# A change to a kernel

A Trainium2 kernel in raw Bass. Each change is traced through the code before it is run; then its result is given, and at the end why.

## The inputs

The reference program's inputs, by name, type and shape:

~~~text
x: float32 [6250, 256]
src: int32 [100000]
dst: int32 [100000]
edge_attr_256: float32 [100000, 256]
edge_attr_64: float32 [100000, 64]
edge_weight: float32 [100000]
L0_gnn_W: float32 [256, 256]
L0_gnn_att_src: float32 [4, 64]
L0_gnn_att_dst: float32 [4, 64]
L0_gnn_bias: float32 [256]
L0_gnn_prelu_a: float32 [1]
L1_gnn_W1: float32 [256, 256]
L1_gnn_b1: float32 [256]
L1_gnn_W2: float32 [256, 256]
L1_gnn_b2: float32 [256]
L1_gnn_gamma: float32 [256]
L1_gnn_beta: float32 [256]
L2_gnn_W: float32 [256, 256]
L2_gnn_b: float32 [256]
L3_gnn_Wq: float32 [256, 256]
L3_gnn_bq: float32 [256]
L3_gnn_Wk: float32 [256, 256]
L3_gnn_bk: float32 [256]
L3_gnn_Wv: float32 [256, 256]
L3_gnn_bv: float32 [256]
L3_gnn_We: float32 [64, 32]
L3_gnn_be: float32 [32]
L3_gnn_Wo: float32 [256, 256]
L3_gnn_bo: float32 [256]
L3_gnn_ln1_g: float32 [256]
L3_gnn_ln1_b: float32 [256]
L3_gnn_ln2_g: float32 [256]
L3_gnn_ln2_b: float32 [256]
L3_gnn_W1: float32 [256, 1024]
L3_gnn_b1: float32 [1024]
L3_gnn_W2: float32 [1024, 256]
L3_gnn_b2: float32 [256]
L3_gnn_alpha: float32 [1]
L3_gnn_beta: float32 [1]
~~~

## The kernel

This version passes the check below. Parts that the changes do not touch are left out, as marked.

~~~python
import numpy as np
from contextlib import ExitStack, contextmanager
import concourse.bass as bass
from concourse import mybir
F32 = mybir.dt.float32
I32 = mybir.dt.int32
BF16 = mybir.dt.bfloat16
ALU = mybir.AluOpType
ACT = mybir.ActivationFunctionType
AX = mybir.AxisListType
P = 128
N = 6250
E = 100000
D = 256
NODE_TILES = -(-N // P)
# ... lines 16 to 18 left out
SPARE_ROW = NODE_TILES * P
GROUP = 4
RING = 4
STEPS = -(-(EDGE_TILES + NODE_TILES - 1) // (GROUP * RING)) * GROUP * RING
PASSES = STEPS // (GROUP * RING)
SEL_TILES = 7
IDX_ROWS = SEL_TILES * P
EA_TILES = STEPS - (NODE_TILES - 1)
# ... lines 27 to 36 left out
    def sem(name):
        held.append(nc.alloc_semaphore(name=name))
        return held[-1]
# ... lines 40 to 43 left out
class Chain:
    def __init__(self, eng, sem, base=0):
        self.eng, self.sem, self.base, self.n = eng, sem, base, 0
    def tick(self, ins):
        ins.then_inc(self.sem, 1)
        self.n += 1
        return ins
    def wait(self):
        self.eng.wait_ge(self.sem, self.base + self.n)
    def then(self, ins):
        self.tick(ins)
        self.wait()
def long_loop(eng, start, end):
    return eng.bass.Fori(start, end, engines=bass.OrderedEngineSet([eng.engine]), hint_back_edge=True)
# ... lines 58 to 66 left out
def wait_if_any(eng, sem, count):
    if not isinstance(count, int) or count > 0:
        eng.wait_ge(sem, count)
def one_ahead(eng, nc, table, top, ahead, now, depth=1):
    def one_pass(it, last):
        steps = None
        if table is not None:
            steps = load_indices(nc, eng, table, it * (RING * GROUP), RING * GROUP, top)
        for q in range(RING):
# ... lines 76 to 79 left out
            now(it, q, steps)
# ... lines 81 to 86 left out
def load_indices(nc, eng, row, at, count, top):
    _, values = nc.values_load_multi_w_load_instructions(
        row[0:1, bass.ds(at, count)], engines=[eng.engine], min_val=0, max_val=top,
        skip_runtime_bounds_check_because="step tables are built in range by prepare()")
# ... lines 91 to 93 left out
def allocate(nc, ctx):
    k = Shared()
    def sb(name, shape, dt=F32):
        return ctx.enter_context(nc.sbuf_tensor(name, shape, dt))
    def dram(name, shape, dt=F32):
        return nc.dram_tensor(name, shape, dt, kind="Internal").ap()
    k.lane = sb("lane", [P, 1])
    k.iota = sb("iota", [P, P])
    k.ident = sb("ident", [P, P])
    k.src_idx = sb("src_idx", [P, STEPS], I32)
# ... lines 104 to 106 left out
    k.weight = sb("weight", [P, STEPS])
    k.first_gap = sb("first_gap", [P, STEPS], BF16)
    k.last_gap = sb("last_gap", [P, STEPS], BF16)
# ... lines 110 to 115 stand in the diff
    k.rows_dloc = dram("rows_dloc", (STEPS, P), BF16)
    k.rows_stop = dram("rows_stop", (STEPS, P + 1))
    k.rows_link = dram("rows_link", (4, STEPS))
# ... lines 119 to 132 left out
def staged(stages, unrolled=False):
    def loop(eng):
        def one_pass(it):
            for b in range(PAIRS):
                for lag, run in stages:
                    if b >= lag:
                        if not (isinstance(it, int) and it == NODE_PASSES):
                            run(it, b - lag)
                    elif not (isinstance(it, int) and it == 0):
# ... lines 142 to 152 left out
def transpose_pair(pe, psum_bank, rows, ident, halves=2):
    for t in range(2):
        for h in range(halves):
            at = (t * halves + h) * P
            ins = pe.transpose(psum_bank[:, at:at + P], rows[:, t, h * P:(h + 1) * P], ident)
    return ins
def prepare(nc, k, src, dst, weight, gcn_bias, x_cols, w, att_src, att_dst, bias):
    with ExitStack() as ctx:
        def sb(name, shape, dt=F32):
            return ctx.enter_context(nc.sbuf_tensor(name, shape, dt))
        sem = ctx.enter_context(semaphores(nc))
        raw = sb("p_raw", [P, 2, SEL_TILES, P], I32)
# ... lines 165 to 167 left out
        step_i32 = sb("p_step_i32", [P, STEPS], I32)
        lane_i32 = sb("p_lane_i32", [P, 1], I32)
        step = sb("p_step", [P, STEPS])
        ones = sb("p_ones", [P, P])
        bound = sb("p_bound", [P, NODE_TILES])
        below = sb("p_below", [P, SEL_TILES, NODE_TILES])
        last = sb("p_last", [NODE_TILES, 1])
        left = sb("p_left", [NODE_TILES, STEPS])
        jrow = sb("p_jrow", [P, STEPS])
        irow = sb("p_irow", [P, STEPS])
        jcol = sb("p_jcol", [P, SEL_TILES])
        lanes = sb("p_lanes", [P, SEL_TILES])
        select = spare[:, 0:SEL_TILES * STEPS].rearrange("p (c s) -> p c s", c=SEL_TILES)
# ... lines 181 to 186 left out
        zero = sb("p_zero", [P, D])
        bias_row = sb("p_bias", [P, D])
        key = sb("p_key", [P, STEPS + 1])
# ... lines 190 to 195 stand in the diff
        link = sb("p_link", [1, 4, STEPS])
        ps = k.psum
        iotas, loaded, dve_done = sem("p_iotas"), sem("p_loaded"), sem("p_dve")
# ... lines 199 to 226 left out
        def tiles_near(lo, hi):
            return range(max(0, lo - (NODE_TILES - 1)) // P, min(hi - 1, EA_TILES - 1) // P + 1)
        block = ctx.enter_context(nc.Block())
        NOPEN = NODE_TILES - 1
# ... lines 231 to 279 left out
        def _(act):
            act.dma_start(bias_row[:], gcn_bias.partition_broadcast(P)).then_inc(bias_landed, 16)
            act.wait_ge(bias_landed, 16)
            for half in k.gcn[1].rearrange("(h t p) d -> h p t d", h=2, p=P):
                act.dma_start(half, bias_row[:].unsqueeze(1).to_broadcast([P, NT // 2, D])).then_inc(table_out, 16)
            act.wait_ge(zeroed, 1)
            for table in k.gcn[2:]:
                for half in table.rearrange("(h t p) d -> h p t d", h=2, p=P):
                    act.dma_start(half, zero[:].unsqueeze(1).to_broadcast([P, NT // 2, D])).then_inc(table_out, 16)
            act.wait_ge(table_out, 16 * 2 * (len(k.gcn) - 1))
        @block.vector
        def _(dve):
# ... lines 292 to 304 left out
            ch.wait()
# ... lines 306 to 312 left out
            ch.wait()
            for a in range(2):
                ch.tick(dve.tensor_scalar(pick[:, a, :], ones[:], lane_is[:, a:a + 1], None, ALU.mult))
            ch.tick(dve.tensor_scalar(pick[:, 2, :], k.iota[:], 1.0, k.lane[:, 0:1], ALU.add, ALU.is_equal))
            ch.tick(dve.tensor_scalar(pick[:, 3, :], k.iota[:], float(P - 1), lane_is[:, 0:1], ALU.is_equal, ALU.mult))
            ch.tick(dve.tensor_scalar(k.anti[:], k.iota[:], k.lane[:, 0:1], float(P - 1), ALU.add, ALU.is_equal))
# ... lines 319 to 325 left out
            ch.then(dve.tensor_tensor(last[:], ps[0:NODE_TILES, 0, 0:1], k.lane[0:NODE_TILES, :], ALU.add))
            dve.tensor_scalar(left[:], step[0:NODE_TILES, :], last[:, 0:1], None, ALU.is_gt).then_inc(left_ready, 1)
# ... lines 328 to 336 left out
            ch.tick(dve.tensor_copy(jrow[:, 0:HALF], ps[:, 1, 0:HALF]))
            ch.tick(dve.tensor_copy(jrow[:, HALF:STEPS], ps[:, 2, 0:HALF]))
            ch.wait()
            ch.then(dve.tensor_tensor(irow[:], step[:], jrow[:], ALU.subtract))
            for c in range(SEL_TILES):
                ins = dve.tensor_scalar(select[:, c, :], irow[:], lanes[:, c:c + 1], None, ALU.is_equal)
            ins.then_inc(select_ready, 1)
            ch.tick(dve.tensor_copy(k.step_j[:], jrow[0:1, :]))
            ch.tick(dve.tensor_copy(k.step_i[:], irow[0:1, :]))
            ch.tick(dve.tensor_tensor(k.keep[:, 1:STEPS], jrow[:, 1:STEPS], jrow[:, 0:STEPS - 1], ALU.is_equal))
            dve.wait_ge(jcol_ready, 1)
            ch.tick(dve.tensor_scalar(jcol[:, 0:SEL_TILES - 1], ps[:, 7, 0:SEL_TILES - 1], float(P), None, ALU.mult))
            ch.then(dve.tensor_scalar(jcol[0:LAST_ROWS, SEL_TILES - 1:SEL_TILES],
                                      ps[0:LAST_ROWS, 7, SEL_TILES - 1:SEL_TILES], float(P), None, ALU.mult))
            dve.sem_inc(jcol_taken, 1)
            dve.wait_ge(slots_ready, 1)
            for h in range(2):
                at = slice(h * HALF, (h + 1) * HALF)
                ch.tick(dve.tensor_copy(k.src_idx[:, at], ps[:, h, 0:HALF]))
                ch.tick(dve.tensor_copy(k.src[:, at], ps[:, h, 0:HALF]))
                ch.tick(dve.scalar_tensor_tensor(out=k.dloc[:, at], in0=jrow[:, at], scalar=-float(P),
                                                   in1=ps[:, 2 + h, 0:HALF], op0=ALU.mult, op1=ALU.add))
                ch.tick(dve.tensor_copy(k.weight[:, at], ps[:, 4 + h, 0:HALF]))
                ch.tick(dve.tensor_copy(key[:, at], ps[:, 2 + h, 0:HALF]))
            ch.wait()
            ch.tick(dve.tensor_scalar(k.first_gap[:], k.dloc[:], 0.0, -BIG, ALU.is_lt, ALU.mult))
            ch.then(dve.tensor_scalar(k.last_gap[:], k.dloc[:], float(P - 1), -BIG, ALU.is_gt, ALU.mult))
# ... lines 364 to 367 left out
            for h in range(2):
                at = slice(h * HALF, (h + 1) * HALF)
                ch.tick(dve.tensor_tensor(k.first_gap[:, at], key[:, at], ps[:, h, 0:HALF], ALU.not_equal))
                ch.tick(dve.tensor_tensor(k.last_gap[:, at], key[:, at], ps[:, 2 + h, 0:HALF], ALU.not_equal))
                ch.tick(dve.tensor_tensor(k.is_last[:, at], key[:, at], ps[:, 4 + h, 0:HALF], ALU.not_equal))
                for a in range(2):
                    ch.tick(dve.tensor_copy(ends[:, a, at], ps[0:1, 2 * a + h, 0:HALF]))
            ch.wait()
            dve.sem_inc(h_ready, BANKS)
            for c in range(SEL_TILES):
                rows = P if c < SEL_TILES - 1 else LAST_ROWS
                dve.wait_ge(rows_ready, c + 1)
                bank = ps[0:rows, 6 + c % 2, 0:2 * P]
# ... lines 381 to 383 left out
                ch.wait()
                dve.sem_inc(rows_out, 1)
            def mask_dlocs():
                ch.tick(dve.tensor_copy(flat(dloc16[:]), flat(dlocbuf[:])))
                ch.tick(dve.tensor_scalar(flat(mask[:]), flat(dlocbuf[:]), 0.0, -BIG, ALU.is_lt, ALU.mult))
                ch.then(dve.tensor_scalar(flat(above[:]), flat(dlocbuf[:]), float(P - 1), -BIG, ALU.is_gt, ALU.mult))
                dve.sem_inc(mask_ready, 1)
            def mask_keys():
                ch.then(dve.tensor_tensor(flat(mask[:]), flat(mask[:]), flat(above[:]), ALU.add))
                ch.then(dve.tensor_tensor(key_rows[:], rowbuf[:, :, 1, :], mask[:], ALU.add))
            def find_stops():
# ... lines 395 to 397 left out
            def scale_gaps():
# ... lines 399 to 401 left out
            def scale_joints():
                ch.tick(dve.tensor_scalar(joint[:, 1:STEPS], joint[:, 1:STEPS], -BIG, None, ALU.mult))
                ch.then(dve.tensor_tensor(ends[:, 0, :], ends[:, 0, :], ends[:, 1, :], ALU.not_equal))
            def scale_ends():
                ch.then(dve.tensor_scalar(ends[:, 0, :], ends[:, 0, :], -BIG, None, ALU.mult))
                ch.tick(dve.tensor_tensor(link[:, 0, :], ends[:, 0, :], joint[:, 0:STEPS], ALU.min))
            def link_back():
                ch.tick(dve.tensor_tensor(link[:, 1, :], ends[:, 0, ::-1], joint[:, STEPS:0:-1], ALU.min))
                ch.tick(dve.tensor_copy(link[:, 2, :], joint[:, 0:STEPS]))
# ... lines 411 to 417 stand in the diff
                wait_if_any(dve, stored[b], it * 16)
                hp = sums(it, b)
                dve.tensor_copy(k.att[:, bass.ds(2 * m, 2), :], hp[:, :, D:WC]).then_inc(parts, 1)
# ... lines 421 to 423 left out
            for it in range(2):
                for b in range(PAIRS):
                    take_pair(it, b)
                    if it * PAIRS + b < len(late_tables):
                        late_tables[it * PAIRS + b]()
            with dve.Fori(2, NODE_PASSES) as it:
                for b in range(PAIRS):
                    take_pair(it, b)
# ... lines 432 to 437 stand in the diff
        @block.tensor
        def _(pe):
            pe.sem_inc(h_done, CREDIT)
            pe.wait_ge(below_ready, 1)
            for c in range(SEL_TILES):
                ins = pe.matmul(ps[0:NODE_TILES, 0, 0:1], below[:, c, :], ones[:, 0:1],
# ... lines 444 to 446 left out
            for h in range(2):
                ins = pe.matmul(ps[:, 1 + h, 0:HALF], ones[0:NOPEN, :], left[0:NOPEN, h * HALF:(h + 1) * HALF],
                                start=True, stop=True)
            ins.then_inc(j_ready, 1)
            for c in range(SEL_TILES):
                rows = P if c < SEL_TILES - 1 else LAST_ROWS
                ins = pe.matmul(ps[0:rows, 7, c:c + 1], left[0:NOPEN, c * P:c * P + rows], ones[0:NOPEN, 0:1],
# ... lines 454 to 456 left out
            for a in range(3):
                for h in range(4):
                    near = tiles_near(h * QUARTER, (h + 1) * QUARTER)
                    for c in near:
                        ins = pe.matmul(ps[:, 2 * a + h // 2, h % 2 * QUARTER:(h % 2 + 1) * QUARTER], tiles[:, c, a, :],
                                        select[:, c, h * QUARTER:(h + 1) * QUARTER],
                                        start=(c == near[0]), stop=(c == near[-1]))
            ins.then_inc(slots_ready, 1)
            def rows_of(b):
                rows = P if b < SEL_TILES - 1 else LAST_ROWS
                near = tiles_near(b * P, b * P + rows)
                for c in near:
                    ins = pe.matmul(ps[0:rows, 6 + b % 2, 0:2 * P], select[:, c, b * P:b * P + rows],
# ... lines 470 to 476 left out
            for h in range(2):
                at = slice(h * HALF, (h + 1) * HALF)
                for a in range(2):
                    pe.matmul(ps[:, 2 * a + h, 0:HALF], pick[:, a, :], key[:, at], start=True, stop=True)
                pe.matmul(ps[:, 4 + h, 0:HALF], pick[:, 2, :], key[:, at], start=True, stop=False)
                ins = pe.matmul(ps[:, 4 + h, 0:HALF], pick[:, 3, :], key[:, h * HALF + 1:(h + 1) * HALF + 1],
# ... lines 483 to 489 left out
            for it in passes(pe, NODE_PASSES):
                for b in range(PAIRS):
                    m = it * PAIRS + b
                    pe.wait_ge(x_landed[b], (it + 1) * 16)
                    pe.wait_ge(h_ready, bank_free(m, b))
                    for t in range(2):
                        for h in range(2):
# ... lines 497 to 502 stand in the diff
    BLOCKS = STEPS // SB
    GB = SB // GROUP
# ... lines 505 to 509 left out
    with ExitStack() as ctx:
        def sb(name, shape, dt=F32):
            return ctx.enter_context(nc.sbuf_tensor(name, shape, dt))
        sem = ctx.enter_context(semaphores(nc))
        idx = [sb(f"e0_idx{u}", [P, SB], I32) for u in range(2)]
# ... lines 515 to 532 left out
        idx_ready, passed = sem("e0_idx_ready"), sem("e0_passed")
# ... lines 534 to 536 left out
        (spread_ready, looked_up, logit_ready, turned, local_ready, ends_ready, links_ready, step_ready, shrink_ready,
         back_ready, arg_ready, weight_ready, weighed, half_weighed, onehot_ready, summed, added, chain, cleared, half_cleared) = (
             sem(f"e0_{n}") for n in (
                 "spread_ready", "looked_up", "logit_ready", "turned", "local_ready", "ends_ready", "links_ready",
                 "step_ready", "shrink_ready", "back_ready", "arg_ready", "weight_ready", "weighed", "half_weighed", "onehot_ready",
                 "summed", "added", "chain", "cleared", "half_cleared"))
# ... lines 543 to 546 left out
        def _(sp):
            sp.wait_ge(cleared, SETUP)
            for it in ends_apart(sp, ROUNDS):
                for u in range(2):
# ... lines 551 to 555 left out
                    for a in range(2):
                        at = n * SB if a == 0 else (STEPS - SB) - n * SB
                        for to, row, lo in ((join, a, 1), (gap, 2 + a, 0)):
                            sp.dma_start(to[u][0:1, a, :, lo:lo + SB],
                                         k.rows_link[row:row + 1, bass.ds(at, SB)].unsqueeze(1)
                                         .to_broadcast([1, H, SB])).then_inc(tables_landed[u], 16)
# ... lines 562 to 567 left out
        def _(pool):
            pool.memset(k.acc[:, NT // 2:NT, :], 0.0).then_inc(half_cleared, 1)
            for it in ends_apart(pool, ROUNDS):
                for u in range(2):
                    n = it * 2 + u
                    pool.wait_ge(idx_ready, n + 1)
                    for q in range(GB):
                        pool.wait_ge(summed, n * SB + (q + 1) * GROUP)
# ... lines 576 to 581 left out
        def _(act):
            for u in range(2):
                act.copy(idx[u][:], k.src_idx[:, u * SB:(u + 1) * SB]).then_inc(idx_ready, 1)
# ... lines 585 to 591 left out
            for it in ends_apart(act, ROUNDS):
                for u in range(2):
                    n = it * 2 + u
                    start = isinstance(it, int) and it == 0 and u == 0
                    for q in range(GB):
# ... lines 597 to 600 left out
                        if q == 3 and not (isinstance(it, int) and it == ROUNDS - 1):
                            act.wait_ge(gathered[u], (it + 1) * (16 * SB))
                            act.copy(idx[u][:], k.src_idx[:, bass.ds((n + 2) * SB, SB)]).then_inc(idx_ready, 1)
# ... lines 604 to 614 left out
        def _(pe):
            pe.sem_inc(summed, 2 * SB)
# ... lines 617 to 628 left out
            def add_up(n, u, q):
# ... lines 630 to 632 left out
                for s in range(GROUP):
                    pe.wait_ge(added, n * NADD + q * GROUP + s + (3 if q else 1))
                    pe.matmul(k.psum[:, s, 0:W], onehot[q % 2][:, s, :], rows[u][:, q * GROUP + s, :],
                              start=True, stop=True).then_inc(summed, 1)
# ... lines 637 to 673 left out
        def _(dve):
# ... lines 675 to 683 left out
            setup.wait()
# ... lines 685 to 696 left out
            def mark(n, q):
                wait_if_any(dve, summed, n * SB + (q - 1) * GROUP + 2 * SB)
# ... lines 699 to 707 left out
            def rescale(n, j):
                at = k.acc[:, bass.ds(j, 1), :].rearrange("p o w -> p (o w)")
                dve.wait_ge(added, n * NADD + GROUP)
                dve.tensor_tensor(at[:, 0:D].rearrange("p (h c) -> p h c", h=H),
                                  at[:, 0:D].rearrange("p (h c) -> p h c", h=H),
                                  scale[:].unsqueeze(2).to_broadcast([P, H, D // H]), ALU.mult).then_inc(added, 1)
                dve.tensor_tensor(at[:, D:D + H], at[:, D:D + H], scale[:], ALU.mult).then_inc(added, 1)
            def add_group(n, q, js):
                for s in range(GROUP):
                    st = q * GROUP + s
                    dve.wait_ge(summed, n * SB + st + 1 + 2 * SB)
# ... lines 719 to 749 left out
            def find_top(n, u, ch):
                dve.wait_ge(back_ready, n + 1)
                steps = bass.ds(n * SB, SB)
# ... lines 753 to 821 left out
def norm_stats(dve, ch, value, stats, mean_var, var_ready):
    for t in range(2):
        ch.tick(dve.bn_stats(stats[:, t, :], value[:, t, :]))
    ch.wait()
# ... lines 826 to 828 left out
        ins = dve.bn_aggr(mean_var[:, t, :], stats[:, t, :])
    ins.then_inc(var_ready, 1)
def norm_apply(dve, ch, out, value, mean_var, std):
# ... lines 832 to 835 left out
    ch.wait()
def norm_scale(dve, ch, mean_var, std, shift):
    ch.then(dve.reciprocal(std[:], std[:]))
    ch.then(dve.scalar_tensor_tensor(out=shift[:], in0=mean_var[:, :, 0], scalar=-1.0, in1=std[:],
                                     op0=ALU.mult, op1=ALU.mult))
def norm_rows(act, out, value, std, shift):
    for t in range(2):
        ins = act.activation(out[:, t, :], value[:, t, :], ACT.Identity, bias=shift[:, t:t + 1], scale=std[:, t:t + 1])
    return ins
def gat_finish(nc, k, x, slope):
    H = 4
    with ExitStack() as ctx:
        def sb(name, shape, dt=F32):
            return ctx.enter_context(nc.sbuf_tensor(name, shape, dt))
        sem = ctx.enter_context(semaphores(nc))
# ... lines 851 to 870 left out
        summed, below_ready = sem("n1_summed"), sem("n1_below_ready")
# ... lines 872 to 894 left out
        def _(act):
# ... lines 896 to 919 left out
            def fall(it, b):
                act.wait_ge(summed, it * PAIRS + b + 1)
# ... lines 922 to 924 left out
        def _(dve):
# ... lines 926 to 928 left out
            ch.then(dve.memset(k.acc[:, NODE_TILES:NT, :], 0.0))
            maxima, weights = (k.acc[:, :, D + a * H:D + (a + 1) * H] for a in (1, 0))
            flag = k.acc[:, :, D + 2 * H:D + 2 * H + 1].to_broadcast([P, NT, H])
# ... lines 932 to 949 left out
            def weigh_sums(it, b):
# ... lines 951 to 953 left out
                for t in range(2):
                    a = scaled[:, bass.ds(2 * m + t, 1), :].rearrange("p o h -> p (o h)")
                    ch.tick(dve.tensor_tensor(
                        y[b][:, t].rearrange("p (h c) -> p h c", h=H),
                        k.acc[:, bass.ds(2 * m + t, 1), 0:D].rearrange("p o (h c) -> p (o h) c", h=H),
                        a.unsqueeze(2).to_broadcast([P, H, D // H]), ALU.mult))
            def combine(it, b):
# ... lines 961 to 964 left out
                ch.wait()
                ch.then(dve.tensor_tensor(y[b][:], y[b][:], hin[b][:], ALU.add))
                dve.sem_inc(summed, 1)
                ch.tick(dve.scalar_tensor_tensor(out=xin[b][:], in0=y[b][:], scalar=0.0, in1=xin[b][:],
                                                 op0=ALU.max, op1=ALU.add))
                assert ch.n == 4
            def bend(it, b):
# ... lines 972 to 975 left out
                ch.wait()
# ... lines 977 to 979 left out
                assert ch.n == 8
            def scale(it, b):
# ... lines 982 to 986 left out
                assert ch.n == 2
            staged([(1, weigh_sums), (1, combine), (2, scale), (1, bend)])(dve)
def gin_edges(nc, k, src_cols, edge_attr):
    ROUND = 10
    BATCH = 5
    RING_TILES = 2 * ROUND * GROUP
    GROUPS = STEPS // GROUP
    TILE_GROUPS = EA_TILES // GROUP
    STALE = -(-(NODE_TILES - 1) // GROUP)
    BATCHES = 2 * ROUND // BATCH
    with ExitStack() as ctx:
        def sb(name, shape, dt=F32):
            return ctx.enter_context(nc.sbuf_tensor(name, shape, dt))
        sem = ctx.enter_context(semaphores(nc))
        tile_src = sb("g_tile_src", [P, TILE_COLS], I32)
        idx = sb("g_idx", [P, BATCHES * BATCH * GROUP], I32)
        rows = sb("g_rows", [P, RING_TILES, D])
        attr = [sb(f"g_attr{a}", [P, GROUP, D]) for a in range(BATCH)]
        onehot = [sb(f"g_onehot{b}", [P, GROUP, P]) for b in range(2)]
        turns = sb("g_turns", [1, STEPS])
        slot_at, part_at, base_at = (sb(f"g_{n}", [1, STEPS], I32) for n in ("slot_at", "part_at", "base_at"))
        zero16 = sb("g_zero16", [1, 2 * D], BF16)
        gathered = [sem(f"g_gathered{q}") for q in range(ROUND)]
        attr_landed = [sem(f"g_attr_landed{a}") for a in range(BATCH)]
        src_landed, slots_ready, slot_chain, idx_ready, passed, moved, added, msg_ready = (
            sem(f"g_{n}") for n in ("src_landed", "slots_ready", "slot_chain", "idx_ready", "passed", "moved", "added",
                                    "msg_ready"))
        onehot_ready, summed, stepped = (sem(f"g_{n}") for n in ("onehot_ready", "summed", "stepped"))
# ... lines 1015 to 1024 left out
        class Group:
            def __init__(self, r, h, q):
                if q >= ROUND:
                    r, h, q = r + 1, h * -1 + 1, q - ROUND
                self.r, self.q, self.g = r, q, r * ROUND + q
                self.slot = h * (ROUND * GROUP) + q * GROUP
                self.has_tiles = not isinstance(r, int) or self.g < TILE_GROUPS
                self.live = not isinstance(r, int) or self.g < GROUPS
# ... lines 1033 to 1035 left out
        def _(sp):
            sp.dma_start(tile_src[:], src_cols).then_inc(src_landed, 16)
            def load(r, q):
                g = r * ROUND + q
                wait_if_any(sp, moved, g - BATCH + 1)
                sp.dma_start(attr[q % BATCH][:], edge_attr[bass.ds(g * (GROUP * P), GROUP * P), :]
                             .rearrange("(s p) d -> p s d", p=P)).then_inc(attr_landed[q % BATCH], 16)
            for r in ends_apart(sp, 20):
                for q in range(ROUND):
                    if not isinstance(r, int) or r * ROUND + q < TILE_GROUPS:
                        load(r, q)
        @block.gpsimd
# ... lines 1048 to 1056 stand in the diff
                                            bass.IndirectOffsetOnAxis(ap=idx[:, s:s + 1], axis=0)
                                            ).then_inc(gathered[n % ROUND], 16)
            for t in ends_apart(pool, 10):
                for n in range(2 * ROUND):
                    if not isinstance(t, int) or t * (2 * ROUND) + n < TILE_GROUPS:
                        gather(t, n)
        @block.scalar
        def _(act):
            act.sem_inc(msg_ready, RING)
            act.wait_ge(src_landed, 16)
            act.copy(idx[:], tile_src[:, 0:BATCHES * BATCH * GROUP]).then_inc(idx_ready, BATCHES)
            def move_group(at):
                act.wait_ge(attr_landed[at.q % BATCH], (at.r * 2 + at.q // BATCH + 1) * 16)
                act.wait_ge(added, at.g + 1)
                act.copy(flat(k.psum[:, 4 + 2 * (at.q % 2):6 + 2 * (at.q % 2), :]), flat(attr[at.q % BATCH][:])
# ... lines 1072 to 1075 left out
            def next_index(r, h, u):
                for q in range(u * BATCH, (u + 1) * BATCH):
                    act.wait_ge(gathered[q], (r + 1) * (16 * GROUP))
                act.copy(idx[:, bass.ds(h * (ROUND * GROUP) + u * (BATCH * GROUP), BATCH * GROUP)],
                         tile_src[:, bass.ds((r + 2) * (ROUND * GROUP) + u * (BATCH * GROUP), BATCH * GROUP)]
                         ).then_inc(idx_ready, 1)
# ... lines 1082 to 1084 left out
            for r, h in walk(act):
                for q in range(ROUND):
# ... lines 1087 to 1092 left out
                    if q % BATCH == BATCH - 1 and (not isinstance(r, int)
                                                   or ((r + 2) * ROUND + q) * GROUP < EA_TILES):
                        next_index(r, h, q // BATCH)
        @block.vector
        def _(dve):
# ... lines 1098 to 1101 left out
            ch.then(dve.tensor_scalar(turns[:], k.step_i[:], float(RING_TILES), None, ALU.is_ge))
            for n in range(2, -(-EA_TILES // RING_TILES)):
                ch.then(dve.scalar_tensor_tensor(out=turns[:], in0=k.step_i[:], scalar=float(n * RING_TILES),
                                                 in1=turns[:], op0=ALU.is_ge, op1=ALU.add))
            dve.scalar_tensor_tensor(out=slot_at[:], in0=turns[:], scalar=-float(RING_TILES), in1=k.step_i[:],
# ... lines 1107 to 1109 left out
            ch.then(dve.tensor_scalar(by_group(base_at), by_group(k.step_j)[:, :, 0:1].to_broadcast([1, GROUPS, GROUP]),
                                      float(NT - GROUP), None, ALU.min))
            ch.then(dve.tensor_tensor(part_at[:], k.step_j[:], base_at[:], ALU.subtract))
            odd = part_at[:].rearrange("o (g b s) -> o g b s", b=2, s=GROUP)[:, :, 1, :]
            dve.tensor_scalar(odd, odd, float(GROUP), None, ALU.add).then_inc(slots_ready, 1)
            def mark(at):
                dve.wait_ge(summed, at.g + 1)
# ... lines 1117 to 1122 left out
            def sum_group(at, j):
                dve.wait_ge(summed, at.g + 1 + 2)
# ... lines 1125 to 1130 left out
            for r, h in walk(dve):
                for q in range(ROUND):
# ... lines 1133 to 1142 left out
        def _(pe):
            pe.sem_inc(summed, 2)
            pe.wait_ge(slots_ready, 2)
            for r, h in walk(pe):
                for q in range(ROUND):
# ... lines 1148 to 1166 left out
                    ins.then_inc(summed, 1)
# ... lines 1168 to 1173 left out
def gin_nodes(nc, k, w1, b1, w2, b2, gamma, beta, w_next):
    with ExitStack() as ctx:
        def sb(name, shape, dt=F32):
            return ctx.enter_context(nc.sbuf_tensor(name, shape, dt))
        sem = ctx.enter_context(semaphores(nc))
# ... lines 1179 to 1268 left out
        def _(pe):
# ... lines 1270 to 1276 left out
            def turn_z(it, b):
                m = it * PAIRS + b
                pe.wait_ge(z_copied, m + 1)
                turn_pair(pe, k.psum[:, Z_BANK], k.acc[:, 2 * m:2 * m + 2, 0:D], k.ident[:]).then_inc(z_turned, 1)
# ... lines 1281 to 1295 left out
            def turn_out(it, b):
# ... lines 1297 to 1299 left out
                turn_pair(pe, k.psum[:, OUT_BANK], out[b], k.ident[:]).then_inc(out_turned, 1)
# ... lines 1301 to 1307 left out
        def _(dve):
# ... lines 1309 to 1313 left out
            def residual(it, b):
# ... lines 1315 to 1325 left out
                assert ch.n == 5
            def inner_norm(it, b):
# ... lines 1328 to 1334 left out
                ch.wait()
# ... lines 1336 to 1339 left out
                ch.wait()
                norm_stats(dve, ch, y[b], stats[b], mean_var[b], var_ready)
                assert ch.n == 8
            def out_scale(it, b):
# ... lines 1344 to 1348 left out
                assert ch.n == 2
            staged([(4, out_scale), (3, inner_norm), (2, residual)])(dve)
def gcn_edges(nc, k, edge_feat, we):
# ... lines 1352 to 1354 left out
    with ExitStack() as ctx:
        def sb(name, shape, dt=F32):
            return ctx.enter_context(nc.sbuf_tensor(name, shape, dt))
        sem = ctx.enter_context(semaphores(nc))
# ... lines 1359 to 1368 left out
        irow = spare[:, 0:STEPS]
        spare = spare[:, STEPS:]
        away, again, row_i = (spare[:, n * STEPS:(n + 1) * STEPS] for n in range(3))
# ... lines 1372 to 1375 left out
        earlier = sb("c_earlier", [P, P])
        before = [sb(f"c_before{b}", [P, GROUP]) for b in range(2)]
        shift = [sb(f"c_shift{q}", [P, GROUP]) for q in range(RING)]
# ... lines 1379 to 1388 stand in the diff
        feat_landed = [sem(f"c_feat_landed{q}") for q in range(RING)]
        rows_stored = [sem(f"c_rows_stored{q}") for q in range(RING)]
        rows_done, rows_copied = sem("c_rows_done"), sem("c_rows_copied")
        ROWS_BANK, BEHIND, TABLE_BANK = 6, 3, 2
        srow_landed = [sem(f"c_srow_landed{q}") for q in range(RING)]
        scattered = [sem(f"c_scattered{a}") for a in range(GROUP)]
        setup, chain, tables, passed = sem("c_setup"), sem("c_chain"), sem("c_tables"), sem("c_passed")
# ... lines 1396 to 1402 stand in the diff
        def _(sp):
            sp.dma_start(we_sb[:], we).then_inc(we_landed, 16)
            def load_feat(g, q):
# ... lines 1406 to 1414 left out
            for it in passes(sp, PASSES):
                for q in range(RING):
# ... lines 1417 to 1422 left out
                    if not isinstance(it, int) or q >= BEHIND:
# ... lines 1424 to 1429 left out
        def _(dve):
# ... lines 1431 to 1436 left out
            ch.tick(dve.tensor_scalar(away, k.src[:], -1.0, float(SPARE_ROW), ALU.mult, ALU.add))
            ch.then(dve.tensor_scalar(earlier[:], k.iota[:], k.lane[:, 0:1], None, ALU.is_lt))
            ch.then(dve.tensor_scalar(away, away, k.lane[:, 0:1], None, ALU.add))
            assert ch.n == FIRST
            def build(it, q):
# ... lines 1442 to 1447 left out
                for s in range(GROUP):
# ... lines 1449 to 1451 left out
                    ch.tick(dve.scalar_tensor_tensor(
                        out=dump[b][:, s, :], in0=srow[q][:, s, :], scalar=k.src[:, bass.ds(st, 1)],
                        in1=earlier[:], op0=ALU.is_equal, op1=ALU.mult, accum_out=before[b][:, s:s + 1]))
                ch.wait()
                dve.sem_inc(built, 1)
                ch.tick(dve.scalar_tensor_tensor(out=shift[q][:], in0=before[b][:], scalar=0.5,
                                                 in1=away[:, bass.ds(g * GROUP, GROUP)],
                                                 op0=ALU.is_gt, op1=ALU.mult))
# ... lines 1460 to 1484 stand in the diff
                dve.wait_ge(passed, g * GROUP + GROUP)
                dve.wait_ge(spread, g + 1 + 2)
                for s in range(GROUP):
# ... lines 1488 to 1493 left out
                    dve.scalar_tensor_tensor(
                        out=to, in0=to, scalar=again[:, bass.ds(st, 1)],
# ... lines 1496 to 1514 left out
        def _(pe):
# ... lines 1516 to 1518 left out
            for n in range(2):
                ins = pe.matmul(k.psum[:, TABLE_BANK + n, 0:HALF], k.ones_row[:], row_i[:, n * HALF:(n + 1) * HALF],
# ... lines 1521 to 1524 left out
            def mix_group(it, q):
# ... lines 1526 to 1534 left out
                pe.wait_ge(rows_copied, g + 1)
                for s in range(GROUP):
                    ins = pe.matmul(k.psum[:, ROWS_BANK + b, s * HEAD_D:(s + 1) * HEAD_D], feat[q][:, s, :], we_sb[:],
# ... lines 1538 to 1549 stand in the diff
                pe.wait_ge(mix_ready, g + 1 + 2)
                wait_if_any(pe, accumulated, (g - 1) * (2 * GROUP) + 2)
                for s in range(GROUP):
# ... lines 1553 to 1557 left out
            one_ahead(pe, nc, k.step_j, NODE_TILES - 1, mix_group, spread_group)
        @block.scalar
        def _(act):
            act.sem_inc(mix_ready, 2)
            act.sem_inc(rows_copied, 2)
            for n in range(4):
                part = SLOTS_KEPT // 4
                act.activation(update[:, n * part:(n + 1) * part, :].rearrange("p t (h l) -> p (t h) l", h=2),
                               k.iota[:].unsqueeze(1).to_broadcast([P, 2 * part, P]), ACT.Copy, scale=0.0
# ... lines 1567 to 1578 left out
        def _(pool):
            for q in range(RING):
                ins = pool.memset(feat[q][EDGE_D:EDGE_D + 1, :, :], 1.0)
# ... lines 1582 to 1590 stand in the diff
                    pool.wait_ge(accumulated, done[q])
                    for a in range(GROUP):
                        at = lap_at + q * GROUP + a
# ... lines 1594 to 1604 left out
def gcn_nodes(nc, k, gamma, beta, wq, wk, wv, bqkv):
    with ExitStack() as ctx:
        def sb(name, shape, dt=F32):
            return ctx.enter_context(nc.sbuf_tensor(name, shape, dt))
        sem = ctx.enter_context(semaphores(nc))
# ... lines 1610 to 1694 left out
        def _(pe):
# ... lines 1696 to 1708 left out
            def turn_xn(it, b):
# ... lines 1710 to 1712 left out
                turn_pair(pe, k.psum[:, b % BANKS], xn[b], k.ident[:]).then_inc(turned, 1)
# ... lines 1714 to 1727 left out
        def _(dve):
# ... lines 1729 to 1735 left out
            ch.wait()
# ... lines 1737 to 1740 left out
            ch.wait()
# ... lines 1742 to 1784 left out
def att_edges(nc, k):
    H = 8
    DH = D // H
    SB = P // H
    BLOCKS = STEPS // SB
    GB = SB // GROUP
    GROUPS = BLOCKS * GB
# ... lines 1792 to 1798 left out
    WEIGH, SUM, ADD = 6, 7, 8
# ... lines 1800 to 1803 left out
    with ExitStack() as ctx:
        def sb(name, shape, dt=F32):
            return ctx.enter_context(nc.sbuf_tensor(name, shape, dt))
        sem = ctx.enter_context(semaphores(nc))
# ... lines 1808 to 1814 left out
        one, minus_lane = sb("s3_one", [P, 1]), sb("s3_minus_lane", [P, 1])
# ... lines 1816 to 1822 left out
        select = sb("s3_select", [4, 4, P])
        limit = sb("s3_limit", [2, 1])
# ... lines 1825 to 1879 left out
        def _(sp):
# ... lines 1881 to 1889 left out
            def load_tables(at):
                wait_if_any(sp, back_ready, at.n)
                sp.dma_start(stop[:], k.rows_stop[bass.ds(at.n * SB, SB), :].unsqueeze(0)
                             .to_broadcast([H, SB, P + 1])).then_inc(tables_landed, 16)
                for a in range(2):
                    begin = at.n * SB if a == 0 else (STEPS - SB) - at.n * SB
                    for to, row, lo in ((join, a, 1), (gap, 2 + a, 0)):
                        sp.dma_start(to[a:a + 1, :, lo:lo + SB],
                                     k.rows_link[row:row + 1, bass.ds(begin, SB)].unsqueeze(1)
                                     .to_broadcast([1, H, SB])).then_inc(tables_landed, 16)
# ... lines 1900 to 1911 left out
        def _(pool):
            def gather(at):
                if at.q == 0:
                    pool.wait_ge(idx_ready, at.n + 1)
                wait_if_any(pool, summed, (at.g - HOLD + 1) * GROUP)
# ... lines 1917 to 1937 left out
        def _(act):
            act.wait_ge(cleared, SETUP)
            for u in range(2):
                act.copy(idx[u][:], k.src_idx[:, u * SB:(u + 1) * SB]).then_inc(idx_ready, 1)
# ... lines 1942 to 1962 left out
            def mark(at):
                wait_if_any(act, summed, (at.g - 1) * GROUP)
# ... lines 1965 to 1983 left out
            def next_index(at):
                wait_if_any(act, reduced, (at.n - 2) * GB)
                act.copy(idx[at.u][:], k.src_idx[:, bass.ds(at.n * SB, SB)]).then_inc(idx_ready, 1)
# ... lines 1987 to 2011 left out
        def _(pe):
# ... lines 2013 to 2022 left out
            def add_up(at):
# ... lines 2024 to 2027 left out
                for s in range(GROUP):
# ... lines 2029 to 2032 left out
                    pe.matmul(k.psum[:, s, 0:W], onehot[at.b][:, s, :], rows[at.u][:, at.q * GROUP + s, D:SLOT],
                              start=True, stop=True).then_inc(summed, 1)
            def turn(at):
                pe.wait_ge(logit_ready, at.n + 1)
                pe.transpose(link[:, 0:P], logit[at.u][:].rearrange("p h s -> p (h s)"), k.ident[:]).then_inc(turned, 1)
# ... lines 2038 to 2042 left out
            def hand_back(at):
                pe.wait_ge(far_ready, at.n + 1)
                steps = bass.ds(at.n * SB, SB)
# ... lines 2046 to 2056 left out
            for n in periods(pe):
                for q in range(GB):
                    done = block_before(n, 1)
# ... lines 2060 to 2070 left out
        def _(dve):
# ... lines 2072 to 2084 left out
            ch.wait()
# ... lines 2086 to 2093 left out
            def add_features(at):
# ... lines 2095 to 2097 left out
                dve.tensor_tensor(to, to, ep.unsqueeze(2).to_broadcast([P, GROUP, H, DH]), ALU.add).then_inc(ep_added, 1)
# ... lines 2099 to 2121 left out
            def carry_on(at):
                dve.wait_ge(ends_ready, at.n + 1)
                dve.tensor_scalar(ends_in[:, :, 0], far[:, :, SB], limit[:, 0:1], None, ALU.min).then_inc(far_chain, 1)
# ... lines 2125 to 2149 left out
            def rescale(at, j):
# ... lines 2151 to 2153 left out
                dve.tensor_tensor(to[:, 0:D].rearrange("p (h c) -> p h c", h=H),
                                  to[:, 0:D].rearrange("p (h c) -> p h c", h=H),
                                  scale.unsqueeze(2).to_broadcast([P, H, DH]), ALU.mult).then_inc(added, 1)
                dve.tensor_tensor(to[:, D:W], to[:, D:W], scale, ALU.mult).then_inc(added, 1)
            def add_step(at, s, j):
# ... lines 2159 to 2161 left out
                dve.wait_ge(summed, at.g * GROUP + s + 1)
# ... lines 2163 to 2166 left out
            for n in periods(dve):
                for q in range(GB):
                    at, done, sums = Group(n, q), block_before(n, 1), Group(n, q, -ADD)
# ... lines 2170 to 2203 left out
def att_nodes(nc, k, wo, w1, w2, b1, rows, mixes, out_dram):
# ... lines 2205 to 2207 left out
    with ExitStack() as ctx:
        def sb(name, shape, dt=F32):
            return ctx.enter_context(nc.sbuf_tensor(name, shape, dt))
        sem = ctx.enter_context(semaphores(nc))
# ... lines 2212 to 2303 left out
        def _(pe):
# ... lines 2305 to 2329 left out
            def turn_avg(it, b):
# ... lines 2331 to 2333 left out
                turn_pair(pe, k.psum[:, AVG_BANK], avg[b % 3], k.ident[:]).then_inc(avg_turned, 1)
# ... lines 2335 to 2344 left out
            def turn_xn(it, b):
# ... lines 2346 to 2348 left out
                turn_pair(pe, k.psum[:, XN_BANK], y[b], k.ident[:]).then_inc(xn_turned, 1)
# ... lines 2350 to 2470 left out
~~~

## The check

Each version is built for the chip and then run in the instruction-level simulator with its race detector on. The run must end, and the outputs must be finite and agree with the reference within bounds. A version can fail by a data race, a semaphore race, a deadlock, NaN or inf, wrong values, a read of memory that it has not written, or a refusal by the build. The simulator fills memory that was never written with NaN and refuses most reads of bytes that still belong to an earlier tile. The race detector takes semaphore waits and drains, with what follows from them, as order. Queue order serves between TensorE's matmuls and transposes, except in the row-tile case below; on another engine it does not order a compute instruction's write after an earlier compute instruction's read, whatever the distance. It also counts as data races, when nothing orders them, two engines on one PSUM bank and 32-partition quadrant, reads included; two matmuls from different row tiles of one tiling mode into one bank and quadrant; and two Pool instructions in which different Q7 cores both read or both write the same 16 partitions, the cores being counted from each operand's start partition. A wait on an engine's compute instruction covers its earlier compute instructions. Most reads of SBUF or PSUM bytes last written under another tensor's name are refused, padding included.

## Change 1, to the kernel above

~~~diff
--- before.py
+++ after.py
@@ -110,6 +110,7 @@
     k.ones_row = sb("ones_row", [1, P])
     k.step_j = sb("step_j", [1, STEPS], I32)
     k.step_i = sb("step_i", [1, STEPS], I32)
+    k.steps_until, k.groups_until = (sb(f"{n}_until", [1, 2 * P], I32) for n in ("steps", "groups"))
     k.psum = ctx.enter_context(nc.psum_tensor("psum", [P, 8, 512], F32))
     k.ones16 = sb("ones16", [1, P], BF16)
     k.rows_src = dram("rows_src", (STEPS, P))
@@ -190,6 +191,8 @@
         key_rows = sb("p_key_rows", [P, SEL_TILES, P])
         stop = sb("p_stop", [P, SEL_TILES, P + 1])
         lane_is = sb("p_lane_is", [P, 2])
+        limit, until = sb("p_limit", [P, 2]), sb("p_until", [P, 4])
+        until_ready, until_turned = sem("p_until_ready"), sem("p_until_turned")
         pick = sb("p_pick", [P, 4, P])
         ends = sb("p_ends", [1, 2, STEPS])
         joint = sb("p_joint", [1, STEPS + 1])
@@ -411,7 +414,25 @@
             def link_joints():
                 ch.then(dve.tensor_copy(link[:, 3, :], joint[:, STEPS:0:-1]))
                 dve.sem_inc(link_ready, 1)
-            late_tables = (mask_dlocs, mask_keys, find_stops, scale_gaps, scale_joints, scale_ends, link_back, link_joints)
+            def count_steps():
+                for n in range(2):
+                    ch.tick(dve.tensor_scalar(limit[:, n:n + 1], k.lane[:], float(GROUP),
+                                              float(GROUP - 1 + n * GROUP * P), ALU.mult, ALU.add))
+                ch.wait()
+                for n in range(2):
+                    ch.then(dve.scalar_tensor_tensor(out=select[:, 0, :], in0=irow[:], scalar=limit[:, n:n + 1],
+                                                     in1=ones[:, 0:1].to_broadcast([P, STEPS]), op0=ALU.is_le,
+                                                     op1=ALU.mult, accum_out=until[:, n:n + 1]))
+            def count_groups():
+                starts = irow[:].rearrange("p (g s) -> p g s", s=GROUP)[:, :, 0]
+                for n in range(2):
+                    ch.then(dve.scalar_tensor_tensor(out=select[:, 0, 0:STEPS // GROUP], in0=starts,
+                                                     scalar=limit[:, n:n + 1],
+                                                     in1=ones[:, 0:1].to_broadcast([P, STEPS // GROUP]), op0=ALU.is_le,
+                                                     op1=ALU.mult, accum_out=until[:, 2 + n:3 + n]))
+                dve.sem_inc(until_ready, 1)
+            late_tables = (mask_dlocs, mask_keys, find_stops, scale_gaps, scale_joints, scale_ends, link_back, link_joints,
+                           count_steps, count_groups)
             def take_pair(it, b):
                 m = it * PAIRS + b
                 dve.wait_ge(h_done, m + 1 + CREDIT)
@@ -432,6 +453,9 @@
             ch = Chain(dve, parts, NT // 2)
             ch.wait()
             ch.then(dve.tensor_copy(k.att16[:, :, :, 0], k.att[:, :, 4:8]))
+            dve.wait_ge(until_turned, 1)
+            dve.tensor_scalar(k.steps_until[:], ps[0:1, 0, 0:2 * P], 2.0, 2.0, ALU.mult, ALU.add)
+            dve.tensor_scalar(k.groups_until[:], ps[0:1, 0, 2 * P:4 * P], 2.0, None, ALU.add)
             ch.then(dve.tensor_tensor(rest[:], k.att[:, :, 4:8], k.att16[:, :, :, 0], ALU.subtract))
             ch.then(dve.tensor_copy(k.att16[:, :, :, 1], rest[:]))
             ch.then(dve.tensor_tensor(k.att16[:, :, :, 2], rest[:], k.att16[:, :, :, 1], ALU.subtract))
@@ -497,6 +521,10 @@
                             ins = pe.matmul(k.psum[:, 2 + 2 * (b % BANKS) + t, 0:WC], xt[b][:, h, t * P:(t + 1) * P], wext[:, h, :],
                                             start=(h == 0), stop=(h == 1))
                     ins.then_inc(h_done, 1)
+            pe.wait_ge(until_ready, 1)
+            for n in range(4):
+                ins = pe.matmul(ps[0:1, 0, n * P:(n + 1) * P], until[:, n:n + 1], k.ident[:], start=True, stop=True)
+            ins.then_inc(until_turned, 1)
 def gat_edges(nc, k):
     H = 4
     SB = P // H
@@ -1048,9 +1076,14 @@
         def _(pool):
             def gather(t, n):
                 g = t * (2 * ROUND) + n
+                exact = not isinstance(t, int)
                 if n % BATCH == 0:
-                    pool.wait_ge(idx_ready, t * BATCHES + n // BATCH + 1)
-                wait_if_any(pool, summed, g - 2 * ROUND + STALE + 1 + 2)
+                    pool.wait_ge(idx_ready, t * BATCHES + n // BATCH + (3 if exact else 1))
+                if exact:
+                    pool.wait_ge(summed, pool.value_load(k.groups_until[0:1, bass.ds(g - 2 * ROUND, 1)],
+                                                         min_val=1, max_val=GROUPS + 2))
+                else:
+                    wait_if_any(pool, summed, g - 2 * ROUND + STALE + 1 + 2)
                 pool.sem_inc(passed, 1)
                 for s in range(n * GROUP, (n + 1) * GROUP):
                     pool.indirect_dma_start(rows[:, s, :], None, k.x1,
@@ -1379,10 +1412,6 @@
         update = sb("c_update", [P, SLOTS_KEPT, D])
         target = sb("c_target", [P, SLOTS_KEPT], I32)
         slot_at = sb("c_slot_at", [1, STEPS], I32)
-        limit = sb("c_limit", [P, 2])
-        until = sb("c_until", [P, 2])
-        done_at = sb("c_done_at", [1, 2 * P], I32)
-        one = sb("c_one", [P, 1])
         we_sb = sb("c_we", [EDGE_D + 1, HEAD_D])
         edge_rows = [sb(f"c_edge_rows{q}", [P, GROUP * HEAD_D]) for q in range(RING)]
         we_landed, ones_ready = sem("c_we_landed"), sem("c_ones_ready")
@@ -1396,7 +1425,6 @@
         built, mixed, mix_ready, spread, accumulated = (
             sem(f"c_{n}") for n in ("built", "mixed", "mix_ready", "spread", "accumulated"))
         row_ready, row_spread, cleared = sem("c_row_ready"), sem("c_row_spread"), sem("c_cleared")
-        until_ready, until_turned, done_ready = sem("c_until_ready"), sem("c_until_turned"), sem("c_done_ready")
         block = ctx.enter_context(nc.Block())
         src_rows = k.rows_src.rearrange("(o s) l -> o (s l)", o=1)
         @block.sync
@@ -1460,25 +1488,14 @@
                 assert ch.n == OPS
             def make_tables():
                 ch = Chain(dve, tables)
-                ch.tick(dve.memset(one[:], 1.0))
                 ch.tick(dve.tensor_scalar(slot_at[:], k.step_i[:], SLOTS_KEPT - 1, None, ALU.bitwise_and))
                 dve.wait_ge(row_spread, 1)
                 for n in range(2):
                     ch.tick(dve.tensor_copy(irow[:, n * HALF:(n + 1) * HALF], k.psum[:, TABLE_BANK + n, 0:HALF]))
-                for n in range(2):
-                    ch.tick(dve.tensor_scalar(limit[:, n:n + 1], k.lane[:], float(GROUP),
-                                              float(GROUP - 1 + n * GROUP * P), ALU.mult, ALU.add))
                 ch.wait()
-                for n in range(2):
-                    ch.then(dve.scalar_tensor_tensor(out=again, in0=irow, scalar=limit[:, n:n + 1],
-                                                     in1=one[:].to_broadcast([P, STEPS]), op0=ALU.is_le, op1=ALU.mult,
-                                                     accum_out=until[:, n:n + 1]))
-                dve.sem_inc(until_ready, 1)
                 ch.tick(dve.memset(again[:, 0:1], 0.0))
                 ch.then(dve.tensor_tensor(again[:, 1:STEPS], irow[:, 1:STEPS], irow[:, 0:STEPS - 1], ALU.is_equal))
-                dve.wait_ge(until_turned, 1)
-                dve.tensor_scalar(done_at[:], k.psum[0:1, TABLE_BANK + 2, 0:2 * P], 2.0, 2.0, ALU.mult, ALU.add
-                                  ).then_inc(done_ready, 1)
+                assert ch.n == 5
             def accumulate(it, q, slots):
                 g = it * RING + q
                 dve.wait_ge(chain, (g + 1) * OPS)
@@ -1538,12 +1555,7 @@
                                     start=True, stop=True)
                 ins.then_inc(rows_done, 1)
                 if isinstance(g, int) and g == 0:
-                    pe.wait_ge(until_ready, 1)
-                    for n in range(2):
-                        ins = pe.matmul(k.psum[0:1, TABLE_BANK + 2, n * P:(n + 1) * P], until[:, n:n + 1], k.ident[:],
-                                        start=True, stop=True)
-                    ins.then_inc(until_turned, 1)
-                    pe.wait_ge(done_ready, 1)
+                    pe.wait_ge(tables, 3)
             def spread_group(it, q, j):
                 g = it * RING + q
                 b = q % 2
@@ -1582,9 +1594,8 @@
             ins.then_inc(ones_ready, 1)
             pool.wait_ge(ones_ready, 1)
             pool.sem_inc(passed, SLOTS_KEPT - GROUP)
-            pool.wait_ge(done_ready, 1)
             def scatter_pass(it, lap_at):
-                done = [pool.value_load(done_at[0:1, bass.ds(it * RING + q, 1)], min_val=GROUP, max_val=2 * STEPS + 2)
+                done = [pool.value_load(k.steps_until[0:1, bass.ds(it * RING + q, 1)], min_val=GROUP, max_val=2 * STEPS + 2)
                         for q in range(RING)]
                 for q in range(RING):
                     g = it * RING + q
~~~

### Trace

1. Hunks in order.
 - allocate: `k.steps_until`, `k.groups_until`, [1,256] I32 each.
 - prepare: `limit` [P,2], `until` [P,4], semaphores `p_until_ready`, `p_until_turned`.
 - late tables: `count_steps` and `count_groups` appended, with `select[:, 0, :]` as dump output; the list goes from 8 to 10.
 - DVE tail: waits `until_turned`, reads PSUM bank 0, writes both I32 tables.
 - PE tail: waits `until_ready`, four matmuls into bank 0, increments `until_turned`.
 - gin gather: in the register loop, `idx_ready` threshold +3 instead of +1, and `summed` threshold from `k.groups_until`.
 - gcn: `limit`, `until`, `done_at`, `one` and three semaphores go; PE waits `tables, 3`; Pool reads `k.steps_until`.

2. Sizes. NODE_TILES = 49. With EDGE_TILES = ceil(100000/128) = 782, STEPS = 832, HALF = 416, GROUPS = 208, EA_TILES = 784, TILE_GROUPS = 196. The table index reaches at most 207 of 256. Two tables add 2 KiB per partition; gcn gives back a little over 1 KiB. The total cannot be formed, since many allocations are left out.

3. Are both new functions called? `if it * PAIRS + b < len(late_tables)` runs over two passes, so 10 slots need PAIRS >= 5. The PAIRS line is left out. If PAIRS were 4, `until_ready` would stay 0 and PE would hang. `staged` uses lag 4, and `k.acc[:, NODE_TILES:NT, :]` makes NT larger than 49. NT = 50 gives 25 pairs, which split as 5 by 5, and ten entries then fit exactly. This is likely but not printed, so it stays a residual risk.

4. count_steps on DVE. The `limit` ticks are followed by `ch.wait()`. Each `scalar_tensor_tensor` reads `irow` (written in this block under its own name), `limit`, and `ones[:, 0:1]` broadcast; shapes are [P,832]. Each uses `ch.then`, so the second write of `select[:, 0, :]` follows the first. Is PE still reading `select`? It feeds the slot matmuls and `rows_of`; DVE has passed `rows_ready, c + 1` up to 7, and the next PE products use `pick` and `key`. Closed for `select` itself; what else `spare` backs is in lines left out. `ch` is rebound to `Chain(dve, parts, NT // 2)` only after the late tables run.

5. count_groups. `starts` is [P,208], as are the output and the broadcast. The columns are `until[:, 2]` and `until[:, 3]`. `dve.sem_inc(until_ready, 1)` follows a `then`, so all four columns are complete.

6. PE matmuls into bank 0. lhsT is [128,1] and rhs the identity, so each output is [1,128]; four fill 512 fp32, exactly 2 KiB. Each has `start=True`: the Trainium skill's PSUM page says this clears bits over the bank, not data, and no column accumulates afterwards. Could another engine still be reading bank 0? DVE's reads of bank 0 (the count, slot and near products) all come before its `until_ready` increment, which follows a `ch.then` wait, and PE waits for that increment before these four matmuls. h uses `2 + 2 * (b % BANKS) + t`, never bank 0.

7. DVE tail. Columns 0:256 become steps*2+2, the old `done_at` formula; 256:512 become groups+2. The two writes carry no increment, yet following `ch.then` waits cover earlier DVE instructions. The operands are PSUM fp32 to I32 SBUF, legal for VectorE. Readers are in later blocks.

8. Is the exact `summed` threshold enough? Gather g overwrites tile group G = g-20 (RING_TILES = 80). i = step - j, and j rises by at most one a step, so i never falls. Any step group reading a tile <= 4G+3 starts at i <= 4G+3 and is counted. `summed` begins at 2 and rises once per group, so count+2 covers all readers. For t=1, n=0: G=0, limit 3. At the top, t=8, n=19: G=159, limit 639, lane 31 of n=1, 512+124+3 = 639. Correct.

9. Can it ask for too much? j <= 48 gives step <= 4G+51, so start group <= G+12 and count <= G+13, which is the old bound with STALE = 12. It never waits longer than before; 1..210 also holds.

10. What did the old wait order in addition? It forced group g-8 to be summed, so the `gathered[n % ROUND]` increments of g-10 were consumed before g reused that semaphore. The exact count may be only about g-19. Could two rounds then mix on one `gathered` semaphore? The new +3 answers: gather batch B = t*4+n//5 waits for B+3, so batch B+2 is written. `next_index` writes batch k+4 only after `act.wait_ge(gathered[q], (r + 1) * (16 * GROUP))` for batch k. With k = B-2 that batch is groups 5B-10..5B-6, exactly g-10 for each q. The order runs gathered to ACT to `idx_ready` to Pool. Closed.

11. Does +3 deadlock? ACT must reach group 5B-6 while Pool has issued groups up to 5B-1. ACT's look-ahead would have to be six groups to stall; PSUM for attr alternates by `at.q % 2`, so a shallow look-ahead is expected, though the call lines are left out. First trip t=1: B=4 needs 7, ACT at group 14, gathers 0..19 issued. Last exact trip, assuming only t=9 is peeled: B=35 needs 38, batch 37 comes from r=16, and ((18)*10+9)*4 = 756 < 784, so it is written. Integer trips keep +1 and the stale wait.

12. gcn tables. Ticks: slot_at 1, two irow copies 2 and 3, wait, memset 4, compare 5; `assert ch.n == 5` holds. `again` is fully written by ticks 4 and 5, so losing its dump role leaves no gap. PE's `tables, 3` means both reads of banks 2 and 3 are done; ticks 4 and 5 come after `ch.wait()`, so they cannot meet it early. Bank 4's table read (for `done_at`) vanishes with the table matmuls that wrote it.

13. Removed `done_ready` on Pool. It protected `done_at` in the same block; the replacement is written in an earlier block. Scatter still waits `accumulated, done[q]`, which covers `update` and `target`. No printed gcn line uses a removed name.

14. Weighing. The riskiest access is the gather into `rows` under the exact count, closed by monotone i and by the `idx_ready` +3 line for the semaphores. Residuals are PAIRS, look-ahead depth, the space total and Pool registers for 20 loads in one body. No printed line shows a failure; the forecast is a pass.

Verdict before the run: it passes the check (chance of passing: 77 in 100).

### Result

The version passed the check. It also gave the right result on a Trainium2 chip.

## Why change 1 passed

A near version failed with a semaphore race:

~~~text
SemaphoreRace: Pool (I-9987) increments semaphore 100:g_gathered0 from 64 to 80 and is not ordered after DVE (I-11571)'s wait for it >= 64, which can be met by Pool (I-9855) (incremented it to 16), Pool (I-9858) (incremented it to 32), Pool (I-9861) (incremented it to 48), Pool (I-9864) (incremented it to 64) and also by Pool (I-9858) (incremented it to 32), Pool (I-9861) (incremented it to 48), Pool (I-9864) (incremented it to 64) and this update: on hardware the wait may pass after either.
~~~

From that version to this one:

~~~diff
--- before.py
+++ after.py
@@ -1021,4 +1021,5 @@
     GROUPS = STEPS // GROUP
     TILE_GROUPS = EA_TILES // GROUP
+    STALE = -(-(NODE_TILES - 1) // GROUP)
     BATCHES = 2 * ROUND // BATCH
     with ExitStack() as ctx:
@@ -1076,9 +1077,12 @@
             def gather(t, n):
                 g = t * (2 * ROUND) + n
+                exact = not isinstance(t, int)
                 if n % BATCH == 0:
-                    pool.wait_ge(idx_ready, t * BATCHES + n // BATCH + 1)
-                if not isinstance(t, int) or t > 0:
+                    pool.wait_ge(idx_ready, t * BATCHES + n // BATCH + (3 if exact else 1))
+                if exact:
                     pool.wait_ge(summed, pool.value_load(k.groups_until[0:1, bass.ds(g - 2 * ROUND, 1)],
                                                          min_val=1, max_val=GROUPS + 2))
+                else:
+                    wait_if_any(pool, summed, g - 2 * ROUND + STALE + 1 + 2)
                 pool.sem_inc(passed, 1)
                 for s in range(n * GROUP, (n + 1) * GROUP):
~~~

The exact count protects only the bytes of `rows`. It can fall well below the old bound, which also kept groups that share a semaphore apart: `gathered[n % ROUND]` serves both group g-10 and group g.

The near version's message shows this fault at the start. Group 0's four gathers bring `g_gathered0` to 64, and the increment to 80 is the first gather of group 10 (t = 0, n = 10). The near version's `if not isinstance(t, int) or t > 0:` gave that trip no `summed` wait. The four initial `idx_ready` credits covered groups 0 to 19, so nothing placed the increment after DVE's wait for 64, nor after all four increments that the wait counts.

The passing version's `else` branch asks `g - 2 * ROUND + STALE + 1 + 2` = 5. Less the credit of 2, groups 0 to 2 are summed, so DVE has taken group 0.

In the register loop the `+ 3` does this work. Group 20 needs `idx_ready` 7, hence the batch whose `next_index` waited for groups 10 to 14. ACT's wait puts group 20's increments after those of group 10, so DVE's wait for the same count is safe too. The near version also pairs `+ 1` with the exact count past t = 0, but its message concerns t = 0, so no message shows that part failing.

The rule is the message's. The Trainium skill's DMA page agrees: two DMAs in flight on one semaphore can satisfy a wait early.

The trace in hindsight. The forecast was right. Step 10 decided it: it asked whether two rounds could mix on one `gathered` semaphore and closed that with `+ 3`; its g-8, B+2 and g-10 recount correctly. Its "gathered to ACT to `idx_ready` to Pool" orders the next increments after ACT's wait, and so after the increments which that wait counted; this also covers DVE's wait, the one that the message names. Step 11 mentions "the stale wait" for integer trips without testing group 10, where the near version broke. Step 4 has one order wrong: DVE reads the `pick` and `key` products before its `rows_ready` waits, so they are not PE's next products after those waits; its conclusion on `select` stands. Steps 3 and 11 leaned on left-out lines (PAIRS, the look-ahead). The result settles these, and the doubts about space and Pool registers.

To carry over. When a slot-reuse wait is loosened to an exact count, check what else the old wait ordered: for each DMA semaphore shared by rounds, find on the first trips and in the steady loop the line that puts the next round's increment after every engine's wait for the last, or after all the increments that those waits count.
